# A change to a kernel

A Trainium2 kernel in Tile for eight cores. Each change is traced through the code before it is run; then its result is given, and at the end why.

## The inputs

From the reference program:

~~~python
kernel_name = 'mk_prb_d2_jaxref_r8_2454fa'
~~~

The reference program's inputs, by name, type and shape, before any split over the cores:

~~~text
L0_attn_x: bfloat16 [2, 1024, 128]
L0_attn_Wq: bfloat16 [128, 1024]
L0_attn_bq: bfloat16 [1024]
L0_attn_Wkv: bfloat16 [128, 256]
L0_attn_bkv: bfloat16 [256]
L0_attn_Wo: bfloat16 [1024, 128]
L0_ffn_router_w: bfloat16 [128, 14]
L0_ffn_w1: bfloat16 [14, 128, 256]
L0_ffn_b1: bfloat16 [14, 256]
L0_ffn_w2: bfloat16 [14, 256, 128]
L0_ffn_b2: bfloat16 [14, 128]
L1_attn_W_in: bfloat16 [128, 512]
L1_attn_W_delta: bfloat16 [256, 256]
L1_attn_b_delta: bfloat16 [256]
L1_attn_W_B: bfloat16 [256, 16]
L1_attn_W_C: bfloat16 [256, 16]
L1_attn_A_log: bfloat16 [256, 16]
L1_attn_D_param: bfloat16 [256]
L1_attn_W_out: bfloat16 [256, 128]
L1_ffn_gate_w: bfloat16 [8, 128]
L1_ffn_w1: bfloat16 [8, 512, 128]
L1_ffn_w2: bfloat16 [8, 128, 512]
~~~

## The kernel

This version passes the check below.

~~~python
import math
from contextlib import ExitStack
import numpy as np
import ml_dtypes
import concourse.bass as bass
from concourse import mybir
F32 = mybir.dt.float32
BF = mybir.dt.bfloat16
ALU = mybir.AluOpType
ACTF = mybir.ActivationFunctionType
AX = mybir.AxisListType
GROUPS = [list(range(8))]
ALL = ("core_a", "core_b", "hbm")
ORDERED = {mybir.EngineType.Activation, mybir.EngineType.DVE, mybir.EngineType.SP, mybir.EngineType.PE}
LNEXP = "natural_log_exp_and_others"
def input_shard_spec():
    return {
        "L0_attn_x": ("core_a", None, None),
        "L1_attn_W_delta": (None, ("core_b", "hbm")),
        "L1_attn_b_delta": (("core_b", "hbm"),),
        "L1_attn_A_log": (("core_b", "hbm"), None),
        "L1_attn_D_param": (("core_b", "hbm"),),
        "L1_ffn_w1": (ALL, None, None),
        "L1_ffn_w2": (ALL, None, None),
    }
def _tables():
    bf = ml_dtypes.bfloat16
    pos = np.arange(1024, dtype=np.float32)[:, None]
    inv = np.exp(-math.log(10000.0) * np.arange(0, 128, 2, dtype=np.float32) / 128)
    ang = pos * inv[None, :]
    pe = np.zeros((1024, 128), np.float32)
    pe[:, 0::2] = np.sin(ang)
    pe[:, 1::2] = np.cos(ang)
    peT = np.ascontiguousarray(pe.T)
    own = np.zeros((4, 128, 288), np.float32)
    for j in range(4):
        own[j, :, 0:256] = peT[:, j::4]
        own[j, :, 256:288] = np.arange(128)[:, None] <= 4 * np.arange(32)[None, :] + j
    mis = np.zeros((128, 248), np.float32)
    mis[:, 0:128] = np.eye(128)
    for d in range(8):
        mis[16 * d:16 * d + 16, 128 + 56 + d] = 1
    return dict(peT=peT.astype(bf), own=own.astype(bf), mis=mis.astype(bf))
def kernel(tc, ins, outs):
    nc = tc.nc
    T = {k: nc.inline_tensor(v, name="tab_" + k) for k, v in _tables().items()}
    V, S, G, PE = nc.vector, nc.scalar, nc.gpsimd, nc.tensor
    sy = nc.sync
    out = outs[0]
    cbd = [nc.dram_tensor(f"cbd{h}", [8 * 128], BF) for h in range(2)]
    ohd = nc.dram_tensor("ohd", [14 * 256], BF)
    with tc.tile_pool(name="w", bufs=1) as wp, tc.tile_pool(name="s", bufs=1) as sp, \
            tc.tile_pool(name="r", bufs=2) as rp, \
            tc.tile_pool(name="ps", bufs=5, space=bass.MemoryType.PSUM) as psp, \
            tc.tile_pool(name="pa", bufs=1, space=bass.MemoryType.PSUM) as pap:
        def ps(shape=(128, 512), dt=F32):
            return psp.tile(list(shape), dt, name="ps", tag="ps")
        main = ExitStack()
        main.enter_context(tc.block(name="main", schedule_with_timeline_sim=True))
        main.enter_context(tc.manual_schedule(engines=ORDERED))
        b_pe = PE.partition_id() // 4
        def table(name):
            tc.keep_in_program_order(S.preload_act_table_set(name))
        table(LNEXP)
        def load(name, shape, src, eng=None):
            t = wp.tile(list(shape), BF, name=name)
            (eng or sy).dma_start(out=t[:], in_=src)
            return t
        x = ins["L0_attn_x"]
        xk = wp.tile([128, 2, 4, 128], BF, name="xk")
        xkv = x[0, :, :].rearrange("(h p g) d -> h p g d", h=2, g=4)
        for h in range(2):
            sy.dma_start(out=xk[:, h, :, :], in_=xkv[h, :, :, :])
        mis = load("mis", (128, 248), T["mis"][:, :], S)
        rw = load("rw", (128, 14), ins["L0_ffn_router_w"][:, :], S)
        wkv = load("wkv", (128, 256), ins["L0_attn_Wkv"][:, :])
        wq = load("wq", (128, 1024), ins["L0_attn_Wq"][:, :])
        j_sy = sy.partition_id() % 4
        own = wp.tile([128, 288], BF, name="own")
        sy.dma_start(out=own[:], in_=T["own"][bass.ds(j_sy, 1), :, :])
        peT = load("peT", (128, 1024), T["peT"][:, :])
        w10 = load("w10", (128, 14, 256), ins["L0_ffn_w1"][:, :, :].rearrange("e d f -> d e f"))
        we1 = load("we1", (128, 4, 128), ins["L1_ffn_w1"][0, :, :].rearrange("(p c) d -> p c d", c=4))
        we2 = load("we2", (128, 512), ins["L1_ffn_w2"][0, :, :])
        bk = load("bk", (128, 1), ins["L0_attn_bkv"][0:128].rearrange("(d o) -> d o", o=1), G)
        bq = load("bq", (128, 8), ins["L0_attn_bq"][:].rearrange("(h d) -> d h", d=128), G)
        b1 = load("b1", (14, 256), ins["L0_ffn_b1"][:, :], G)
        b2 = load("b2", (14, 128), ins["L0_ffn_b2"][:, :], G)
        bv = load("bv", (128, 1), ins["L0_attn_bkv"][128:256].rearrange("(d o) -> d o", o=1), G)
        dpar = wp.tile([128, 1], BF, name="dpar")
        G.memset(dpar[:], 0.0)
        wout = wp.tile([128, 4, 128], BF, name="wout")
        wno = wp.tile([128, 2, 64], BF, name="wno")
        ident = mis[:, 0:128]
        mask = own[:, 256:288]
        eps = wp.tile([128, 1], F32, name="eps")
        V.memset(eps[:], 1e-5)
        nh = wp.tile([128, 1], F32, name="nh")
        V.memset(nh[:], -0.5)
        junk = wp.tile([128, 512], BF, name="junk")
        V.memset(junk[:], 0.0)
        warm = pap.tile([128, 512], F32, name="warm", tag="yp")
        for _ in range(8):
            PE.matmul(warm[:], lhsT=junk[:, 0:128], rhs=junk[:], start=True, stop=True)
        j_v = V.partition_id() % 4
        b_v = V.partition_id() // 4
        vv = sp.tile([128, 8, 132], BF, name="vv")
        V.memset(vv[:, :, 128:129], 1.0)
        identf = wp.tile([128, 128], F32, name="identf")
        G.tensor_copy(out=identf[:], in_=ident)
        rwf = sp.tile([128, 14], F32, name="rwf")
        G.tensor_copy(out=rwf[:], in_=rw[:])
        ohT = sp.tile([128, 256], BF, name="ohT")
        G.memset(ohT[:], 0.0)
        xo = sp.tile([128, 2, 128], BF, name="xo")
        bkf = sp.tile([128, 1], F32, name="bkf")
        G.tensor_copy(out=bkf[:], in_=bk[:])
        bvf = sp.tile([128, 1], F32, name="bvf")
        G.tensor_copy(out=bvf[:], in_=bv[:])
        bqf = sp.tile([128, 8], F32, name="bqf")
        G.tensor_copy(out=bqf[:], in_=bq[:])
        mvk = sp.tile([128, 2, 4, 2], F32, name="mvk")
        rsk = sp.tile([128, 2, 4], F32, name="rsk")
        kept = {}
        def once(name, shape, dt=F32):
            if name not in kept:
                kept[name] = sp.tile(shape, dt, name=name)
            return kept[name]
        def ln_stats(xs, mv, nm, gap=None):
            n = len(xs)
            st = once("st" + nm, [128, n, 6])
            for k in range(n):
                V.bn_stats(out=st[:, k, :], in_=xs[k])
            if gap:
                gap()
            for k in range(n):
                V.bn_aggr(out=mv[k], in_=st[:, k, :])
        def rstd_act(h):
            S.activation(out=rsk[:, h, :], in_=mvk[:, h, :, 1], func=ACTF.Ln, bias=eps[:, 0:1])
            S.activation(out=rsk[:, h, :], in_=rsk[:, h, :], func=ACTF.Exp, scale=-0.5)
        def ln_apply(o, xin, mean, rs, eng=V):
            eng.tensor_scalar(out=o, in0=xin, scalar1=mean, scalar2=rs, op0=ALU.subtract, op1=ALU.mult)
        xnk = sp.tile([128, 2, 4, 128], BF, name="xnk")
        xnT = sp.tile([128, 1024], BF, name="xnT")
        kT = sp.tile([128, 1024], BF, name="kT")
        xno = sp.tile([128, 2, 128], F32, name="xno")
        xnoTf = sp.tile([128, 2, 128], F32, name="xnoTf")
        xnoT = sp.tile([128, 256], BF, name="xnoT")
        def ln_norm(h, eng):
            for g in range(4):
                ln_apply(xnk[:, h, g, :], xk[:, h, g, :], mvk[:, h, g, 0:1], rsk[:, h, g:g + 1], eng)
        def ln_T(h):
            tp = ps((128, 4, 128), BF)
            for g in range(4):
                PE.transpose(tp[:, g, :], xnk[:, h, g, :], ident)
                if h == 0:
                    PE.matmul(warm[:, 0:128 if g < 3 else 512], lhsT=ident,
                              rhs=xnk[:, 0, 0 if g == 3 else g:g + 1, :].rearrange("p g d -> p (g d)"), start=True,
                              stop=True)
            o = xnT[:, h * 512:(h + 1) * 512].rearrange("d (p g) -> d g p", g=4)
            if h == 0:
                S.copy(out=o, in_=tp[:])
            else:
                V.tensor_copy(out=o, in_=tp[:])
        kps = {}
        def k_mm(h, eng):
            p = kps[h] = ps()
            sl = slice(h * 512, (h + 1) * 512)
            PE.matmul(p[:], lhsT=wkv[:, 0:128], rhs=xnT[:, sl], start=True, stop=eng is not S)
            if eng is S:
                PE.matmul(p[:], lhsT=ident, rhs=peT[:, sl], start=False, stop=True)
                S.activation(out=kT[:, sl], in_=p[:], func=ACTF.Identity, bias=bkf[:, 0:1])
        def k_out(h):
            sl = slice(h * 512, (h + 1) * 512)
            V.scalar_tensor_tensor(out=kT[:, sl], in0=kps[h][:], scalar=bkf[:, 0:1], in1=peT[:, sl], op0=ALU.add,
                                   op1=ALU.add)
        def v_mm(h):
            p = ps((128, 4, 128))
            for k in range(4):
                kb = 4 * h + k
                PE.matmul(p[:, k, :], lhsT=xnT[:, kb * 128:(kb + 1) * 128], rhs=wkv[:, 128:256], start=True, stop=True)
            S.copy(out=vv[:, 4 * h:4 * h + 4, 0:128], in_=p[:])
        qT = sp.tile([128, 8, 8, 32], BF, name="qT")
        def q_mm(hh, eng):
            p = ps((128, 2, 256))
            for k in range(2):
                h = hh * 2 + k
                PE.matmul(p[:, k, :], lhsT=wq[:, h * 128:(h + 1) * 128], rhs=xnoT[:], start=True, stop=eng is V)
                if eng is not V:
                    PE.matmul(p[:, k, :], lhsT=ident, rhs=own[:, 0:256], start=False, stop=True)
            for k in range(2):
                h = hh * 2 + k
                o = qT[:, h, :, :].rearrange("p g r -> p (g r)")
                if eng is V:
                    V.scalar_tensor_tensor(out=o, in0=p[:, k, :], scalar=bqf[:, h:h + 1], in1=own[:, 0:256],
                                           op0=ALU.add, op1=ALU.add)
                else:
                    S.activation(out=o, in_=p[:, k, :], func=ACTF.Identity, bias=bqf[:, h:h + 1])
        scale = 1.0 / math.sqrt(128)
        oT = sp.tile([128, 2, 8, 4, 32], BF, name="oT")
        zall = sp.tile([128, 4, 4], F32, name="zall")
        class Chunk:
            def __init__(self, c):
                self.c = c
                self.order = ([0, 1] if c > 1 else []) + [2 * c, 2 * c + 1] + list(range(2 if c > 1 else 0, 2 * c))
                self.left = {0: 0, 2: 0}
                for kb in self.order:
                    for blk in self.blocks(kb):
                        self.left[blk // 2 * 2] += 1
                self.seen = set()
                self.pend = []
                self.todo = list(self.order)
                self.oa = None
            def blocks(self, kb):
                return range(2 if kb == 2 * self.c + 1 else 0, 4)
            def score(self, n=1):
                c = self.c
                for _ in range(n):
                    kb = self.todo.pop(0)
                    off = 256 if kb == 2 * c + 1 else 0
                    p = ps()
                    PE.matmul(p[:, off:], lhsT=kT[:, kb * 128:(kb + 1) * 128],
                              rhs=qT[:, :, 2 * c + off // 256:2 * c + 2, :].rearrange("p h g r -> p g h r"),
                              start=True, stop=True)
                    pt = rp.tile([128, 512], BF, name="pt", tag="pt", bufs=8)
                    S.activation(out=pt[:, off:], in_=p[:, off:], func=ACTF.Exp, scale=scale)
                    if kb >= 2 * c:
                        v = pt[:, off:off + 256].rearrange("p (h r) -> p h r", h=8)
                        G.tensor_tensor(out=v, in0=v, in1=mask.unsqueeze(1).to_broadcast([128, 8, 32]), op=ALU.mult)
                    self.pend.append((kb, pt))
            def pv(self, n=1):
                if self.oa is None:
                    self.oa = pap.tile([128, 4, 256], F32, name="oa", tag="oa")
                for _ in range(n):
                    kb, pt = self.pend.pop(0)
                    for blk in self.blocks(kb):
                        bank = blk // 2 * 2
                        self.left[bank] -= 1
                        PE.matmul(self.oa[:, blk, 0:129], lhsT=pt[:, blk * 128:(blk + 1) * 128], rhs=vv[:, kb, 0:129],
                                  start=bank not in self.seen, stop=self.left[bank] == 0)
                        self.seen.add(bank)
            def norm(self):
                rz = rp.tile([128, 4, 1], F32, name="rz", tag="rz")
                V.reciprocal(out=rz[:], in_=self.oa[:, :, 128:129])
                self.on = rp.tile([128, 4, 128], BF, name="on", tag="on")
                V.tensor_tensor(out=self.on[:], in0=self.oa[:, :, 0:128], in1=rz[:].to_broadcast([128, 4, 128]),
                                op=ALU.mult)
                V.tensor_copy(out=zall[:, self.c, :], in_=self.oa[:, :, 128])
            def flip(self, eng=None):
                c = self.c
                p = ps((128, 4, 128), BF)
                for blk in range(4):
                    PE.transpose(p[:, blk, :], self.on[:, blk, :], ident)
                g0 = 2 * (c % 2)
                o = oT[:, c // 2, :, g0:g0 + 2, :].rearrange("p h g r -> p g h r")
                src = p[:].rearrange("p b (h r) -> p (b h) r", h=4).rearrange("p (g h) r -> p g h r", g=2)
                if eng is V:
                    for g in range(2):
                        V.tensor_scalar(out=o[:, g, :, :], in0=src[:, g, :, :], scalar1=bvf[:, 0:1], scalar2=None,
                                        op0=ALU.add)
                else:
                    S.activation(out=o, in_=src, func=ACTF.Identity, bias=bvf[:, 0:1])
        wr = sp.tile([128, 2], F32, name="wr")
        oh = sp.tile([128, 2, 14], F32, name="oh")
        ex = sp.tile([128, 2, 14], F32, name="ex")
        def route():
            lp = ps((128, 2, 14))
            for h in range(2):
                PE.matmul(lp[:, h, :], lhsT=xnoTf[:, h, :], rhs=rwf[:], start=h == 0, stop=h == 1)
            mx = sp.tile([128, 2, 1], F32, name="mx")
            V.reduce_max(out=mx[:], in_=lp[:], axis=AX.X)
            V.tensor_tensor(out=oh[:], in0=lp[:], in1=mx[:].to_broadcast([128, 2, 14]), op=ALU.is_ge)
            V.tensor_tensor(out=ex[:], in0=lp[:], in1=mx[:].to_broadcast([128, 2, 14]), op=ALU.subtract)
        def route_w():
            sm = sp.tile([128, 2], F32, name="sm")
            for h in range(2):
                S.activation(out=ex[:, h, :], in_=ex[:, h, :], func=ACTF.Exp, accum_out=sm[:, h:h + 1])
            return sm
        def route_T():
            op = ps((14, 2, 128))
            for h in range(2):
                PE.transpose(op[:, h, :], oh[:, h, :], identf[:])
            V.tensor_copy(out=ohT[0:14, :], in_=op[:].rearrange("p a b -> p (a b)"))
        msk = [sp.tile([128, 7, 256], BF, name=f"msk{k}") for k in range(2)]
        xm = [sp.tile([128, 7, 256], BF, name=f"xm{k}") for k in range(2)]
        def load_msk(k):
            sy.dma_start(out=msk[k][:].rearrange("p e t -> p (e t)"),
                         in_=ohd[1792 * k:1792 * k + 1792].rearrange("(o f) -> o f", o=1).to_broadcast([128, 1792]))
        hid = []
        def masks_pe(e, n):
            p = ps((128, 2, 256))
            for k in range(n):
                PE.matmul(p[:, k, :], lhsT=mis[:, e + k:e + k + 1].to_broadcast([128, 128]), rhs=ohT[:], start=True,
                          stop=True)
            V.tensor_tensor(out=xm[0][:, e:e + n, :], in0=p[:, 0:n, :],
                            in1=xnoT[:].unsqueeze(1).to_broadcast([128, n, 256]), op=ALU.mult)
        def masks(k, lo, n):
            V.tensor_tensor(out=xm[k][:, lo:lo + n, :], in0=msk[k][:, lo:lo + n, :],
                            in1=xnoT[:].unsqueeze(1).to_broadcast([128, n, 256]), op=ALU.mult)
        def ffn0_in(e):
            if not hid:
                hid.append(pap.tile([128, 2, 256], F32, name="hid", tag="yp"))
            for c in range(2):
                PE.matmul(hid[0][:, c, :], lhsT=w10[:, e, c::2], rhs=xm[e // 7][:, e % 7, :], start=(e + c == 0),
                          stop=(e + c == 14))
        def ffn0_bias():
            for c in range(2):
                PE.matmul(hid[0][:, c, :], lhsT=b1[:, c::2], rhs=ohT[0:14, :], start=False, stop=False)
        gm = [[sp.tile([128, 14, 128], BF, name=f"gm{c}{h}") for h in range(2)] for c in range(2)]
        gt = sp.tile([128, 2, 256], BF, name="gt")
        def ffn0_act():
            S.activation(out=gt[:], in_=hid[0][:], func=ACTF.Gelu)
        def ffn0_mask(c, h, ks=(0, 1)):
            sl = slice(h * 128, (h + 1) * 128)
            for k in ks:
                V.tensor_tensor(out=gm[c][h][:, 7 * k:7 * k + 7, :], in0=msk[k][:, :, sl],
                                in1=gt[:, c, sl].unsqueeze(1).to_broadcast([128, 7, 128]), op=ALU.mult)
        x1 = sp.tile([128, 2, 128], F32, name="x1")
        xn1Tf = sp.tile([128, 2, 128], F32, name="xn1Tf")
        xw = [128, 129]
        xn1T = [sp.tile([128, xw[h]], BF, name=f"xn1T{h}") for h in range(2)]
        xall = [sp.tile([128, 8, xw[h]], BF, name=f"xall{h}") for h in range(2)]
        xas = {}
        sms = {}
        def x1_moe(h, c, es=range(14)):
            if c + es[0] == 0:
                xas[h] = pap.tile([128, 128], F32, name="xmoe", tag="yp")
            p = xas[h]
            for e in es:
                PE.matmul(p[:], lhsT=gm[c][h][:, e, :], rhs=w20[:, e, c, :], start=(e == 0 and c == 0), stop=False)
            if c + es[-1] == 14:
                PE.matmul(p[:], lhsT=ohT[0:14, h * 128:(h + 1) * 128], rhs=b2[:], start=False, stop=True)
        def x1_wo(h):
            pw = pap.tile([128, 128], F32, name="xwo", tag="oa") if h else ps((128, 128))
            for k in range(8):
                PE.matmul(pw[:], lhsT=oT[:, h, k, :, :].rearrange("p g r -> p (g r)"), rhs=wo[:, k, :],
                          start=(k == 0), stop=(k == 7))
            xa = rp.tile([128, 128], F32, name="xa", tag="xa")
            sms[h] = (xa, pw)
        def x1_sum(h, gap=None):
            xa, pw = sms[h]
            V.tensor_tensor(out=xa[:], in0=pw[:], in1=xo[:, h, :], op=ALU.add)
            if gap:
                gap()
            V.scalar_tensor_tensor(out=x1[:, h, :], in0=xas[h][:], scalar=wr[:, h:h + 1], in1=xa[:],
                                   op0=ALU.mult, op1=ALU.add)
        def x1_norm(h, between=None, gap=None):
            mv = once(f"mvx{h}", [128, 2])
            if gap:
                gap()
            ln_stats([x1[:, h, :]], [mv[:]], f"x{h}", gap)
            if gap:
                gap()
            rs = once(f"rsx{h}", [128, 1])
            V.tensor_scalar(out=rs[:], in0=mv[:, 1:2], scalar1=1e-5, scalar2=None, op0=ALU.add)
            G.tensor_tensor(out=rs[:], in0=rs[:], in1=nh[:], op=ALU.pow)
            if between:
                between()
            xn = rp.tile([128, 128], F32, name="xn1", tag="xn1")
            ln_apply(xn[:], x1[:, h, :], mv[:, 0:1], rs[:, 0:1])
            xas[h] = xn
        def x1_send(h):
            tp = ps((128, 128))
            PE.transpose(tp[:], xas[h][:], identf[:])
            if h == 0:
                V.tensor_copy(out=xn1T[h][:, 0:128], in_=tp[:])
            else:
                S.copy(out=xn1T[h][:, 0:128], in_=tp[:])
            with tc.collective(replica_groups=GROUPS, shared_outs=[xall[h][:]], sems=1) as cc:
                (recv,) = cc.sems
                cc.remote_dma_broadcast_einops(xall[h][:], xn1T[h][:], remote_sem=recv, repeat="R p f -> S p R f")
                cc.wait_inc(recv, 16, acquire=[xall[h][:]])
            S.copy(out=xn1Tf[:, h, :], in_=tp[:])
        zin = sp.tile([128, 16], F32, name="zin")
        ones = sp.tile([128, 1], BF, name="ones")
        G.memset(ones[:], 1.0)
        flag = sp.tile([1, 1], mybir.dt.int32, name="flag")
        def guard_count():
            z = zall[:].rearrange("p a b -> p (a b)")
            G.tensor_scalar(out=zin[:], in0=z, scalar1=1e-30, scalar2=None, op0=ALU.is_gt)
            V.scalar_tensor_tensor(out=zin[:], in0=z, scalar=1e30, in1=zin[:], op0=ALU.is_lt, op1=ALU.mult,
                                   accum_out=xn1T[1][:, 128:129])
        def guard_sum():
            p = ps((1, 8))
            PE.matmul(p[:], lhsT=ones[:], rhs=xall[1][:, :, 128], start=True, stop=True)
            bad = sp.tile([1, 8], F32, name="bad")
            tot = sp.tile([1, 1], F32, name="tot")
            S.activation(out=bad[:], in_=p[:], func=ACTF.Copy, scale=-1.0, bias=2048.0, accum_out=tot[:])
            S.copy(out=flag[:], in_=tot[:])
        def attention_by_max():
            mrow = rp.tile([128, 128], F32, name="xa", tag="xa")
            mbig = rp.tile([128, 128], F32, name="xn1", tag="xn1")
            mk = rp.tile([128, 4, 32], BF, name="mk", tag="mk")
            V.tensor_copy(out=mk[:], in_=mask.unsqueeze(1).to_broadcast([128, 4, 32]))
            mp = ps((128, 128), BF)
            PE.transpose(mp[:], mk[:].rearrange("p h r -> p (h r)"), ident)
            V.tensor_copy(out=mrow[:], in_=mp[:])
            V.tensor_scalar(out=mbig[:], in0=mrow[:], scalar1=1.0, scalar2=3e38, op0=ALU.subtract, op1=ALU.mult)
            for blk in range(8):
                nk = (blk + 1) * 128
                parts = [(lo, min(512, nk - lo)) for lo in range(0, nk, 512)]
                for hq in range(2):
                    qb = rp.tile([128, 4, 32], BF, name="mk", tag="mk")
                    V.tensor_copy(out=qb[:], in_=qT[:, 4 * hq:4 * hq + 4, blk, :])
                    m2 = rp.tile([128, 2], F32, name="m2", tag="m2")
                    sc = []
                    for k, (lo, n) in enumerate(parts):
                        p = ps()
                        PE.matmul(p[:, 0:n], lhsT=qb[:].rearrange("p h r -> p (h r)"), rhs=kT[:, lo:lo + n], start=True,
                                  stop=True)
                        t = rp.tile([128, 512], F32, name="th", tag="a", bufs=5)
                        V.tensor_copy(out=t[:, 0:n], in_=p[:, 0:n])
                        if lo + n == nk:
                            V.tensor_tensor(out=t[:, n - 128:n], in0=t[:, n - 128:n], in1=mrow[:], op=ALU.mult)
                            V.tensor_tensor(out=t[:, n - 128:n], in0=t[:, n - 128:n], in1=mbig[:], op=ALU.add)
                        V.reduce_max(out=m2[:, k:k + 1], in_=t[:, 0:n], axis=AX.X)
                        sc.append(t)
                    m = m2[:, 0:1]
                    if len(parts) == 2:
                        V.tensor_tensor(out=m, in0=m, in1=m2[:, 1:2], op=ALU.max)
                    o = ps((128, 132))
                    for k, (lo, n) in enumerate(parts):
                        V.tensor_scalar(out=sc[k][:, 0:n], in0=sc[k][:, 0:n], scalar1=m, scalar2=None, op0=ALU.subtract)
                        e = rp.tile([128, 512], BF, name="pt", tag="pt", bufs=8)
                        S.activation(out=e[:, 0:n], in_=sc[k][:, 0:n], func=ACTF.Exp, scale=scale)
                        ep = ps((128, 4, 128), BF)
                        for i in range(n // 128):
                            PE.transpose(ep[:, i, :], e[:, i * 128:(i + 1) * 128], ident)
                        et = rp.tile([128, 512], BF, name="pt", tag="pt", bufs=8)
                        V.tensor_copy(out=et[:, 0:n], in_=ep[:, 0:n // 128, :].rearrange("p a b -> p (a b)"))
                        for i in range(n // 128):
                            PE.matmul(o[:, 0:129], lhsT=et[:, i * 128:(i + 1) * 128], rhs=vv[:, lo // 128 + i, 0:129],
                                      start=(lo + i == 0), stop=(lo + (i + 1) * 128 == nk))
                    rz = rp.tile([128, 1], F32, name="sm1", tag="sm1")
                    V.reciprocal(out=rz[:], in_=o[:, 128:129])
                    w = rp.tile([128, 128], BF, name="mk", tag="mk")
                    V.tensor_scalar(out=w[:], in0=o[:, 0:128], scalar1=rz[:, 0:1], scalar2=None, op0=ALU.mult)
                    wp_ = ps((128, 128), BF)
                    PE.transpose(wp_[:], w[:], ident)
                    S.activation(out=oT[:, blk // 4, 4 * hq:4 * hq + 4, blk % 4, :],
                                 in_=wp_[:].rearrange("p (h r) -> p h r", h=4), func=ACTF.Identity, bias=bvf[:, 0:1])
        def again():
            for d in (st, m1, hts, xas, sms, gst):
                d.clear()
            attention_by_max()
            for h in range(2):
                x1_moe(h, 0)
                x1_moe(h, 1)
                x1_wo(h)
                x1_sum(h)
                x1_norm(h)
                x1_send(h)
                gate_a(h)
                gate_b(h)
                gate_c(h)
                gate_d(h)
                moe_in(h)
                moe_rep(h)
                moe_xc(h)
                for e in range(8):
                    moe_l1(h, e)
                    moe_l2(h, e)
                moe_out(h)
            for h in range(2):
                pre_u(h)
                pre_uo(h)
                pre_delta(h)
                pre_bc(h)
                pre_du(h)
                pre_d(h)
                for i in range(8):
                    spread(h, i)
                    tile_a(h, i)
                    tile_b(h, i)
                    tile_scan(h, i)
                    if i:
                        tile_y(h, i - 1)
                tile_c(h, 7)
                tile_y(h, 7)
                mamba_out(h)
                final_mm(h)
                final_add(h)
        wall = sp.tile([128, 8, 1024], BF, name="wall")
        def expert_T():
            wtp = ps((128, 8, 128), BF)
            for c in range(4):
                PE.transpose(wtp[:, c, :], we1[:, c, :], ident)
            for c in range(4):
                PE.transpose(wtp[:, 4 + c, :], we2[:, c::4], ident)
            return wtp
        def send_experts(wtp):
            wt = sp.tile([128, 1024], BF, name="wt")
            wtpf = wtp[:].rearrange("p a b -> p (a b)")
            V.tensor_copy(out=wt[:], in_=wtpf)
            with tc.collective(replica_groups=GROUPS, shared_outs=[wall[:]], sems=1, stream="w") as cc:
                (recv,) = cc.sems
                cc.remote_dma_broadcast_einops(wall[:], wt[:], remote_sem=recv, repeat="R p f -> S p R f")
                cc.wait_inc(recv, 16, acquire=[wall[:]])
        nA = sp.tile([128, 8], F32, name="nA")
        winh = sp.tile([128, 256], BF, name="winh")
        wnoh = sp.tile([128, 2, 64], BF, name="wnoh")
        wbr = sp.tile([128, 2, 8, 16], BF, name="wbr")
        wcr = sp.tile([128, 2, 8, 16], BF, name="wcr")
        dD = sp.tile([128, 64], BF, name="dD")
        sel = sp.tile([64, 64, 16], BF, name="sel")
        self_ = sel[:].rearrange("p d n -> p (d n)")
        bdlf = sp.tile([64, 1], F32, name="bdlf")
        def ssm_consts():
            G.tensor_copy(out=bdlf[:], in_=bdl[:])
            S.activation(out=nA[:], in_=alog[:], func=ACTF.Exp)
            G.tensor_scalar(out=winh[:], in0=win[:], scalar1=0.5, scalar2=None, op0=ALU.mult)
            G.tensor_scalar(out=wnoh[:], in0=wno[:], scalar1=0.5, scalar2=None, op0=ALU.mult)
            G.tensor_copy(out=wbr[:], in_=wb[:].unsqueeze(2).to_broadcast([128, 2, 8, 16]))
            G.tensor_copy(out=wcr[:], in_=wc[:].unsqueeze(2).to_broadcast([128, 2, 8, 16]))
            G.tensor_tensor(out=dD[:], in0=mis[:, 0:64], in1=dpar[:, 0:1].to_broadcast([128, 64]), op=ALU.mult)
            G.tensor_scalar(out=nA[:], in0=nA[:], scalar1=-1.0, scalar2=None, op0=ALU.mult)
        G.tensor_copy(out=sel[:], in_=mis[0:64, 0:64].unsqueeze(2).to_broadcast([64, 64, 16]))
        st = {}
        def pre_u(h, mid=()):
            rhs = xall[h][:, :, 0:128].rearrange("p (b j) q -> p b q j", b=2)[:, bass.ds(b_pe, 1), :, :].rearrange(
                "p o q j -> p (o q) j")
            uT = rp.tile([128, 2, 512], BF, name="uT", tag="uT")
            uo = rp.tile([128, 512], BF, name="uo", tag="uo")
            if h == 1:
                table("silu_and_others")
            pm = []
            for c in range(3):
                p = ps()
                w = winh if h == 0 else win
                wn = wnoh if h == 0 else wno
                lw = w[:, c * 128:(c + 1) * 128] if c < 2 else wn[:].rearrange("p a b -> p (a b)")
                PE.matmul(p[:], lhsT=lw, rhs=rhs, start=True, stop=True)
                pm.append(p)
            o = [uT[:, 0, :], uT[:, 1, :], uo[:]]
            th = []
            for c in range(3):
                if h == 1:
                    S.activation(out=o[c], in_=pm[c][:], func=ACTF.Silu)
                else:
                    th.append(rp.tile([128, 512], F32, name="th", tag="a", bufs=5))
                    S.activation(out=th[c][:], in_=pm[c][:], func=ACTF.Tanh)
            for f in mid:
                f()
            if h == 0:
                def half(c):
                    V.scalar_tensor_tensor(out=o[c], in0=th[c][:], scalar=1.0, in1=pm[c][:], op0=ALU.add, op1=ALU.mult)
                half(0)
                half(1)
                st[h, "uo"] = lambda: half(2)
            table("softplus" if h == 0 else LNEXP)
            st[h] = dict(uo=uo, uT=uT, hs={})
        def pre_uo(h):
            if h == 0:
                st[h, "uo"]()
        def pre_delta(h, mid=None):
            s = st[h]
            pd = ps()
            for c in range(2):
                PE.matmul(pd[0:64, :], lhsT=wdl[:, c, :], rhs=s["uT"][:, c, :], start=(c == 0), stop=(c == 1))
            if mid:
                mid()
            if h == 0:
                s["dd"] = rp.tile([64, 2, 512], BF, name="dd", tag="dd")
                S.activation(out=s["dd"][:, 0, :], in_=pd[0:64, :], func=ACTF.Softplus, bias=bdlf[:, 0:1])
                table("exp_and_others")
                return
            e = rp.tile([64, 512], F32, name="spe", tag="spe", bufs=1)
            V.tensor_scalar(out=e[:], in0=pd[0:64, :], scalar1=bdl[:, 0:1], scalar2=40.0, op0=ALU.add, op1=ALU.min)
            S.activation(out=e[:], in_=e[:], func=ACTF.Exp)
            S.activation(out=e[:], in_=e[:], func=ACTF.Ln, bias=1.0)
            s["e"], s["pd"] = e, pd
        def pre_bc(h, qs=(0, 1)):
            s = st[h]
            if "bc" not in s:
                s["bc"] = rp.tile([128, 2, 512], BF, name="bc", tag="bc")
            bc = s["bc"]
            for q in qs:
                w = (wbr, wcr)[q]
                p = ps()
                for c in range(2):
                    PE.matmul(p[:], lhsT=w[:, c, :, :].rearrange("p a b -> p (a b)"), rhs=s["uT"][:, c, :],
                              start=(c == 0), stop=(c == 1))
                S.copy(out=bc[:, q, :], in_=p[:])
        def pre_d0(h):
            s = st[h]
            if h == 0:
                return
            s["dd"] = rp.tile([64, 2, 512], BF, name="dd", tag="dd")
            V.scalar_tensor_tensor(out=s["dd"][:, 0, :], in0=s["pd"][0:64, :], scalar=bdl[:, 0:1], in1=s["e"][:],
                                   op0=ALU.add, op1=ALU.max)
        def pre_d1(h):
            s = st[h]
            V.tensor_tensor(out=s["dd"][:, 1, :], in0=s["dd"][:, 0, :], in1=s["uo"][0:64, :], op=ALU.mult)
            s["dr"] = {}
        def pre_du(h):
            pre_d0(h)
            pre_d1(h)
        def spread(h, i):
            s = st[h]
            if i < 2:
                for k in range(2):
                    p = ps()
                    PE.matmul(p[:], lhsT=self_[:, i * 128:(i + 1) * 128], rhs=s["dd"][:, k, :], start=True, stop=True)
                    if k == 0:
                        a = rp.tile([128, 512], F32, name="a", tag="a", bufs=5)
                        S.activation(out=a[:], in_=p[:], func=ACTF.Exp, scale=nA[:, i:i + 1])
                        s[i] = a
                    else:
                        s["dr"][i] = p
            else:
                dr = rp.tile([128, 2, 512], BF, name="dr", tag="drt", bufs=8)
                s["dr"][i] = dr
                sy.dma_start(out=dr[:], in_=s["dd"][8 * i:8 * i + 8, :, :].rearrange("d k t -> d (k t)").unsqueeze(
                    1).to_broadcast([8, 16, 1024]))
        def pre_d(h):
            yp = pap.tile([128, 512], F32, name="yp", tag="yp")
            PE.matmul(yp[64:128, :], lhsT=dD[:], rhs=st[h]["uo"][:], start=True, stop=False)
            st[h]["yp"] = yp
        def tile_a(h, i):
            s = st[h]
            if i not in s:
                a = rp.tile([128, 512], F32, name="a", tag="a", bufs=5)
                S.activation(out=a[:], in_=s["dr"][i][:, 0, :], func=ACTF.Exp, scale=nA[:, i:i + 1])
                s[i] = a
        def tile_b(h, i):
            s = st[h]
            bb = rp.tile([128, 512], BF, name="bb", tag="bb", bufs=4)
            if i < 2:
                V.tensor_tensor(out=bb[:], in0=s["dr"][i][:], in1=s["bc"][:, 0, :], op=ALU.mult)
            else:
                G.tensor_tensor(out=bb[:], in0=s["dr"][i][:, 1, :], in1=s["bc"][:, 0, :], op=ALU.mult)
            s[i] = (s[i], bb)
        def tile_scan(h, i, mid=None):
            s = st[h]
            a, bb = s[i]
            hs = rp.tile([128, 512], BF, name="hs", tag="hs", bufs=9)
            V.tensor_tensor_scan(out=hs[:], data0=a[:], data1=bb[:],
                                 initial=0.0 if h == 0 else st[0]["hs"][i][:, 511:512], op0=ALU.mult, op1=ALU.add)
            s["hs"][i] = hs
            if mid:
                mid()
            if i:
                tile_c(h, i - 1)
        def tile_c(h, i):
            s = st[h]
            hc = rp.tile([128, 512], BF, name="hc", tag="hc", bufs=5)
            (G if i in (2, 4, 5, 6) else V).tensor_tensor(out=hc[:], in0=s["hs"][i][:], in1=s["bc"][:, 1, :], op=ALU.mult)
            s[i] = hc
        def busy(n, t=junk):
            w = ps()
            for _ in range(n):
                PE.matmul(w[:], lhsT=ident, rhs=t[:], start=True, stop=True)
        def tile_y(h, i, keep=0):
            if keep:
                busy(keep, st[h][i])
            PE.matmul(st[h]["yp"][64:128, :], lhsT=mis[:, 128 + 56 - 8 * i:128 + 120 - 8 * i], rhs=st[h][i][:],
                      start=False, stop=(i == 7))
        ys = [sp.tile([128, 8, 128], BF, name=f"ys{h}") for h in range(2)]
        yr = [sp.tile([128, 8, 128], BF, name=f"yr{h}") for h in range(2)]
        for h in range(2):
            G.memset(ys[h][64:128, :, :], 0.0)
        def mamba_out(h):
            s = st[h]
            V.tensor_tensor(out=ys[h][64:128, :, :].rearrange("p (b j) q -> p b q j", b=2)[:, bass.ds(b_v, 1), :, :].rearrange(
                "p o q j -> p (o q) j"),
                            in0=s["yp"][64:128, :].rearrange("p (q j) -> p q j", j=4),
                            in1=s["uo"][64:128, :].rearrange("p (q j) -> p q j", j=4), op=ALU.mult)
            with tc.collective(replica_groups=GROUPS, shared_outs=[yr[h][64:128, :, :]], sems=1) as cc:
                (recv,) = cc.sems
                inc = cc.remote_dma_broadcast_einops(yr[h][64:128, :, :], ys[h][64:128, :, :], remote_sem=recv,
                                                     rearrange="R P S F -> S P R F")
                cc.wait_inc(recv, inc, acquire=[yr[h][64:128, :, :]])
        cbT = [sp.tile([8, 128], BF, name=f"cbT{h}") for h in range(2)]
        cbr = [sp.tile([128, 8, 128], BF, name=f"cbr{h}") for h in range(2)]
        gwf = sp.tile([128, 8], F32, name="gwf")
        gst = {}
        def gate_w():
            gp = ps((128, 8), BF)
            PE.transpose(gp[:], gw[:], mis[0:8, 0:8])
            S.copy(out=gwf[:], in_=gp[:])
        def gate_a(h):
            lp = ps((128, 8))
            PE.matmul(lp[:], lhsT=xn1Tf[:, h, :], rhs=gwf[:], start=True, stop=True)
            lg = rp.tile([128, 8], F32, name="lg", tag="lg")
            S.copy(out=lg[:], in_=lp[:])
            gst[h] = lg
        def gate_ops(h):
            lg = gst[h]
            t8 = rp.tile([128, 8], F32, name="t8", tag="t8")
            ge = rp.tile([128, 8], F32, name="ge", tag="ge")
            sm = rp.tile([128, 1], F32, name="sm1", tag="sm1")
            V.max(out=t8[:], in_=lg[:])
            yield
            V.tensor_scalar(out=ge[:], in0=lg[:], scalar1=t8[:, 1:2], scalar2=None, op0=ALU.is_ge)
            yield
            V.tensor_scalar(out=lg[:], in0=lg[:], scalar1=t8[:, 0:1], scalar2=None, op0=ALU.subtract)
            S.activation(out=lg[:], in_=lg[:], func=ACTF.Exp)
            yield
            V.tensor_tensor(out=ge[:], in0=ge[:], in1=lg[:], op=ALU.mult)
            yield
            V.reduce_sum(out=sm[:], in_=ge[:], axis=AX.X)
            yield
            V.reciprocal(out=sm[:], in_=sm[:])
            yield
            V.tensor_scalar(out=ge[:], in0=ge[:], scalar1=sm[:, 0:1], scalar2=None, op0=ALU.mult)
            gst[h] = (ge, lg)
            yield
        def gate_b(h):
            gst[h, "ops"] = gate_ops(h)
            for _ in range(3):
                next(gst[h, "ops"])
        def gate(h):
            next(gst[h, "ops"])
        def gate_c(h):
            for _ in gst[h, "ops"]:
                pass
        def gate_d(h):
            op = ps((8, 128))
            PE.transpose(op[:], gst[h][0][:], identf[:])
            S.copy(out=cbT[h][:], in_=op[:])
        xc = [sp.tile([128, 8, 128], BF, name=f"xc{h}") for h in range(2)]
        def moe_in(h):
            sy.dma_start(out=cbd[h][:].rearrange("(e t) -> e t", e=8), in_=cbT[h][:])
        def moe_rep(h):
            sy.dma_start(out=cbr[h][:].rearrange("p e t -> p (e t)"),
                         in_=cbd[h][:].rearrange("(o f) -> o f", o=1).to_broadcast([128, 1024]))
        def moe_xc(h):
            V.tensor_tensor(out=xc[h][:], in0=cbr[h][:], in1=xn1T[h][:, 0:128].unsqueeze(1).to_broadcast([128, 8, 128]),
                            op=ALU.mult)
        m1 = {}
        hts = {}
        def moe_l1(h, e):
            p = ps((128, 4, 128))
            for c in range(4):
                PE.matmul(p[:, c, :], lhsT=wall[:, e, c * 128:(c + 1) * 128], rhs=xc[h][:, e, :], start=True, stop=True)
            ht = rp.tile([128, 4, 128], BF, name="ht", tag="ht", bufs=3)
            S.activation(out=ht[:], in_=p[:], func=ACTF.Relu)
            hts[h, e] = ht
        def moe_l2(h, e):
            if h not in m1:
                m1[h] = ps((128, 128)) if h else pap.tile([128, 4, 256], F32, name="m1", tag="oa")
                if not h:
                    m1[h] = m1[h][:, 0, 0:128]
            for c in range(4):
                PE.matmul(m1[h] if not h else m1[h][:], lhsT=hts[h, e][:, c, :], rhs=wall[:, e, 512 + c * 128:512 + (c + 1) * 128],
                          start=(e == 0 and c == 0), stop=(e == 7 and c == 3))
        base = sp.tile([128, 2, 128], F32, name="base")
        on = sp.tile([128, 2, 128], BF, name="own_out")
        oall = [sp.tile([128, 8, 128], BF, name=f"oall{h}") for h in range(2)]
        def moe_out(h):
            V.tensor_tensor(out=base[:, h, :], in0=m1[h] if not h else m1[h][:], in1=x1[:, h, :], op=ALU.add)
        ov = out[:, :, :].rearrange("b (h q j) d -> h q b j d", h=2, j=4)
        fin = {}
        def final_mm(h):
            fin[h] = p = ps((128, 128))
            for r in range(8):
                PE.matmul(p[:], lhsT=yr[h][64:128, r, :], rhs=wout[64:128, r % 4, :], start=(r == 0), stop=(r == 7))
        def final_add(h):
            V.tensor_tensor(out=on[:, h, :], in0=fin[h][:], in1=base[:, h, :], op=ALU.add)
            with tc.collective(replica_groups=GROUPS, shared_outs=[oall[h][:]], sems=1, stream="w") as cc:
                (recv,) = cc.sems
                cc.remote_dma_broadcast_einops(oall[h][:], on[:, h, :], remote_sem=recv, repeat="R p f -> S p R f")
                cc.wait_inc(recv, 16, acquire=[oall[h][:]])
            for b in range(2):
                (S if b * h else sy).dma_start(out=ov[h, :, b, :, :], in_=oall[h][:, 4 * b:4 * b + 4, :])
        def fill(n):
            w = pap.tile([128, 512], F32, name="warm", tag="yp")
            for _ in range(n):
                PE.matmul(w[:], lhsT=junk[:, 0:128], rhs=junk[:], start=True, stop=True)
        mvo = sp.tile([128, 2, 2], F32, name="mvo")
        rso = sp.tile([128, 2], F32, name="rso")
        for h in range(2):
            ln_stats([xk[:, h, g, :] for g in range(4)], [mvk[:, h, g, :] for g in range(4)], f"k{h}")
            rstd_act(h)
        V.tensor_copy(out=mvo[:], in_=mvk[:, :, bass.ds(j_v, 1), :].rearrange("p h o s -> p h (o s)"))
        ln_norm(0, V)
        ln_T(0)
        V.tensor_copy(out=rso[:], in_=rsk[:, :, bass.ds(j_v, 1)].rearrange("p h o -> p (h o)"))
        tpos = []
        for k in range(2):
            ln_apply(xno[:, k, :], xk[:, k, bass.ds(j_v, 1), :].rearrange("p o d -> p (o d)"), mvo[:, k, 0:1],
                     rso[:, k:k + 1])
            tpo = ps((128, 128))
            PE.transpose(tpo[:], xno[:, k, :], identf[:])
            tpos.append(tpo)
        PE.matmul(warm[:], lhsT=ident, rhs=xnk[:, 0, :, :].rearrange("p g d -> p (g d)"), start=True, stop=True)
        for k in range(2):
            V.tensor_copy(out=xnoTf[:, k, :], in_=tpos[k][:])
        for k in range(2):
            S.copy(out=xnoT[:, k * 128:(k + 1) * 128], in_=tpos[k][:])
        ln_norm(1, G)
        route()
        V.tensor_copy(out=xo[:], in_=xk[:, :, bass.ds(j_v, 1), :].rearrange("p h o d -> p h (o d)"))
        k_mm(0, S)
        route_T()
        sy.dma_start(out=ohd[:].rearrange("(e t) -> e t", e=14), in_=ohT[0:14, :])
        sy.dma_start(out=dpar[0:64, :], in_=ins["L1_attn_D_param"][:].rearrange("(d o) -> d o", o=1))
        win = load("win", (128, 256), ins["L1_attn_W_in"][:, 0:256])
        for k in range(2):
            sy.dma_start(out=wno[:, k, :], in_=ins["L1_attn_W_in"][:, bass.ds(j_sy * 64 + 256 * k, 64)])
        load_msk(1)
        load_msk(0)
        w20 = load("w20", (128, 14, 2, 128), ins["L0_ffn_w2"][:, :, :].rearrange("e (p c) d -> p e c d", c=2))
        wo = load("wo", (128, 8, 128), ins["L0_attn_Wo"][:, :].rearrange("(h d) e -> d h e", d=128))
        wdl = load("wdl", (128, 2, 64), ins["L1_attn_W_delta"][:, :].rearrange("(c k) m -> k c m", c=2))
        bdl = load("bdl", (64, 1), ins["L1_attn_b_delta"][:].rearrange("(d o) -> d o", o=1))
        wb = load("wb", (128, 2, 16), ins["L1_attn_W_B"][:, :].rearrange("(c k) m -> k c m", c=2))
        wc = load("wc", (128, 2, 16), ins["L1_attn_W_C"][:, :].rearrange("(c k) m -> k c m", c=2))
        alog = load("alog", (128, 8), ins["L1_attn_A_log"][:, :].rearrange("(i d) n -> (d n) i", i=8))
        sy.dma_start(out=wout[64:128, :, :], in_=ins["L1_attn_W_out"][:, :].rearrange("(j k) m -> k j m", j=4))
        gw = load("gw", (8, 128), ins["L1_ffn_gate_w"][:, :])
        c0, c1, c2, c3 = Chunk(0), Chunk(1), Chunk(2), Chunk(3)
        sm = route_w()
        q_mm(0, S)
        masks_pe(0, 2)
        masks_pe(2, 2)
        q_mm(1, V)
        masks_pe(4, 2)
        ffn0_in(0)
        ffn0_in(1)
        q_mm(2, S)
        masks_pe(6, 1)
        ffn0_in(2)
        ffn0_in(3)
        q_mm(3, V)
        v_mm(0)
        for e in range(4, 7):
            ffn0_in(e)
        ln_T(1)
        c0.score(2)
        c1.score(2)
        k_mm(1, None)
        ffn0_bias()
        V.reciprocal(out=wr[:], in_=sm[:])
        masks(1, 0, 3)
        masks(1, 3, 4)
        k_out(1)
        c1.score(1)
        ffn0_in(7)
        c1.score(1)
        table("gelu_and_others")
        ffn0_in(8)
        ffn0_in(9)
        c0.pv(2)
        c0.norm()
        for e in range(10, 14):
            ffn0_in(e)
        ffn0_act()
        table("exp_and_others")
        c1.pv(4)
        c0.flip()
        c2.score(2)
        ffn0_mask(0, 0)
        c1.norm()
        x1_moe(0, 0)
        ffn0_mask(1, 0)
        c1.flip()
        c2.score(1)
        x1_moe(0, 1)
        x1_wo(0)
        v_mm(1)
        c2.score(1)
        x1_sum(0)
        c2.score(2)
        c3.score(1)
        c2.pv(4)
        x1_norm(0, lambda: ffn0_mask(0, 1, (0,)))
        ffn0_mask(0, 1, (1,))
        c3.score(1)
        c2.pv(2)
        x1_send(0)
        c2.norm()
        c3.score(2)
        wtp = expert_T()
        c3.score(2)
        send_experts(wtp)
        ssm_consts()
        c2.flip(V)
        c3.pv(2)
        gate_w()
        c3.score(1)
        c3.pv(1)
        c3.score(1)
        ffn0_mask(1, 1)
        c3.pv(3)
        gate_a(0)
        c3.pv(2)
        gate_b(0)
        pre_u(0, (c3.norm,))
        x1_moe(1, 0)
        c3.flip(V)
        x1_moe(1, 1, range(7))
        pre_delta(0)
        x1_moe(1, 1, range(7, 14))
        x1_wo(1)
        pre_uo(0)
        pre_d1(0)
        for i in range(2, 5):
            spread(0, i)
        x1_sum(1, lambda: gate(0))
        pre_bc(0, (0,))
        spread(0, 0)
        def rest0():
            pre_bc(0, (1,))
            tile_b(0, 0)
            gate_d(0)
            moe_in(0)
        x1_norm(1, rest0, lambda: gate(0))
        guard_count()
        x1_send(1)
        spread(0, 1)
        for i in range(5, 8):
            spread(0, i)
        moe_rep(0)
        busy(3)
        tile_scan(0, 0)
        tile_b(0, 1)
        tile_a(0, 2)
        tile_b(0, 2)
        gate_a(1)
        gst[1, "ops"] = gate_ops(1)
        tile_a(0, 3)
        tile_b(0, 3)
        pre_d(0)
        busy(4)
        tile_scan(0, 1, lambda: gate(1))
        gate(1)
        gate(1)
        tile_a(0, 4)
        tile_b(0, 4)
        gate(1)
        tile_scan(0, 2, lambda: gate(1))
        gate(1)
        pre_u(1)
        busy(4)
        tile_scan(0, 3)
        gate(1)
        def gate1():
            gate_d(1)
            moe_in(1)
        pre_delta(1, gate1)
        moe_rep(1)
        busy(3)
        moe_xc(0)
        tile_a(0, 5)
        tile_b(0, 5)
        moe_l1(0, 0)
        tile_scan(0, 4)
        tile_y(0, 0)
        tile_a(0, 6)
        tile_b(0, 6)
        pre_du(1)
        for i in range(2, 8):
            spread(1, i)
        pre_bc(1, (0,))
        moe_l1(0, 1)
        moe_l2(0, 0)
        tile_scan(0, 5)
        tile_y(0, 1)
        tile_a(0, 7)
        tile_b(0, 7)
        pre_bc(1, (1,))
        spread(1, 0)
        moe_l1(0, 2)
        moe_l2(0, 1)
        tile_y(0, 2)
        tile_scan(0, 6)
        spread(1, 1)
        tile_y(0, 3)
        moe_l1(0, 3)
        moe_l2(0, 2)
        tile_scan(0, 7)
        tile_a(1, 2)
        tile_b(1, 2)
        moe_l1(0, 4)
        moe_l2(0, 3)
        tile_y(0, 4)
        tile_b(1, 0)
        tile_b(1, 1)
        tile_c(0, 7)
        tile_scan(1, 0)
        tile_a(1, 3)
        tile_b(1, 3)
        moe_xc(1)
        tile_y(0, 5)
        tile_y(0, 6)
        moe_l1(0, 5)
        moe_l2(0, 4)
        tile_y(0, 7)
        steps = [(0, 6), (0, 7)] + [(1, e) for e in range(8)]
        l2 = [(0, 5)]
        def moe_step():
            if steps:
                moe_l1(*steps[0])
                l2.append(steps.pop(0))
            if len(l2) > 1 or (l2 and not steps):
                moe_l2(*l2.pop(0))
        for i in range(1, 8):
            if i < 5:
                tile_a(1, i + 3)
                tile_b(1, i + 3)
            if i < 6:
                moe_step()
            if i == 2:
                pre_d(1)
            if i > 2:
                tile_y(1, i - 3)
            tile_scan(1, i)
            if i < 6:
                moe_step()
            if i == 1:
                mamba_out(0)
            if i == 4:
                moe_out(0)
            if i == 6:
                final_mm(0)
        tile_c(1, 7)
        final_add(0)
        tile_y(1, 5)
        while l2:
            moe_step()
        tile_y(1, 6)
        tile_y(1, 7)
        mamba_out(1)
        moe_out(1)
        guard_sum()
        final_mm(1)
        final_add(1)
        main.close()
        fv = nc.values_load(flag[0:1, 0:1], min_val=0, max_val=16384)
        with tc.If(fv > 0):
            again()
~~~

## The check

Each version is built for the chip and then run in the instruction-level simulator with its race detector on. The run must end, and the outputs must be finite and agree with the reference within bounds. A version can fail by a data race, a semaphore race, a deadlock, NaN or inf, wrong values, a read of memory that it has not written, or a refusal by the build. The simulator fills memory that was never written with NaN and refuses most reads of bytes that still belong to an earlier tile. Tile gives a tile its slot at its first write; tiles of one tag take their slots in the order in which the code first writes them, while other ready work may be reordered; a deadlock over slots is found when the kernel is built.

## Change 1, to the kernel above

~~~diff
--- before.py
+++ after.py
@@ -460,7 +460,6 @@
                 for e in range(8):
                     moe_l1(h, e)
                     moe_l2(h, e)
-                moe_out(h)
             for h in range(2):
                 pre_u(h)
                 pre_uo(h)
@@ -738,25 +737,19 @@
             hts[h, e] = ht
         def moe_l2(h, e):
             if h not in m1:
-                m1[h] = ps((128, 128)) if h else pap.tile([128, 4, 256], F32, name="m1", tag="oa")
-                if not h:
-                    m1[h] = m1[h][:, 0, 0:128]
+                m1[h] = ps((128, 128))[:] if h else pap.tile([128, 4, 256], F32, name="m1", tag="oa")[:, 0, 0:128]
             for c in range(4):
-                PE.matmul(m1[h] if not h else m1[h][:], lhsT=hts[h, e][:, c, :], rhs=wall[:, e, 512 + c * 128:512 + (c + 1) * 128],
-                          start=(e == 0 and c == 0), stop=(e == 7 and c == 3))
-        base = sp.tile([128, 2, 128], F32, name="base")
+                PE.matmul(m1[h], lhsT=hts[h, e][:, c, :], rhs=wall[:, e, 512 + c * 128:512 + (c + 1) * 128],
+                          start=(e == 0 and c == 0), stop=False)
         on = sp.tile([128, 2, 128], BF, name="own_out")
         oall = [sp.tile([128, 8, 128], BF, name=f"oall{h}") for h in range(2)]
-        def moe_out(h):
-            V.tensor_tensor(out=base[:, h, :], in0=m1[h] if not h else m1[h][:], in1=x1[:, h, :], op=ALU.add)
         ov = out[:, :, :].rearrange("b (h q j) d -> h q b j d", h=2, j=4)
         fin = {}
         def final_mm(h):
-            fin[h] = p = ps((128, 128))
             for r in range(8):
-                PE.matmul(p[:], lhsT=yr[h][64:128, r, :], rhs=wout[64:128, r % 4, :], start=(r == 0), stop=(r == 7))
+                PE.matmul(m1[h], lhsT=yr[h][64:128, r, :], rhs=wout[64:128, r % 4, :], start=False, stop=(r == 7))
         def final_add(h):
-            V.tensor_tensor(out=on[:, h, :], in0=fin[h][:], in1=base[:, h, :], op=ALU.add)
+            V.tensor_tensor(out=on[:, h, :], in0=m1[h], in1=x1[:, h, :], op=ALU.add)
             with tc.collective(replica_groups=GROUPS, shared_outs=[oall[h][:]], sems=1, stream="w") as cc:
                 (recv,) = cc.sems
                 cc.remote_dma_broadcast_einops(oall[h][:], on[:, h, :], remote_sem=recv, repeat="R p f -> S p R f")
@@ -876,24 +869,24 @@
         send_experts(wtp)
         ssm_consts()
         c2.flip(V)
+        gate_w()
         c3.pv(2)
-        gate_w()
         c3.score(1)
+        gate_a(0)
         c3.pv(1)
         c3.score(1)
+        gate_b(0)
         ffn0_mask(1, 1)
         c3.pv(3)
-        gate_a(0)
-        c3.pv(2)
-        gate_b(0)
-        pre_u(0, (c3.norm,))
+        pre_u(0, (lambda: c3.pv(2),))
         x1_moe(1, 0)
+        x1_moe(1, 1, range(7))
+        c3.norm()
+        pre_delta(0)
+        pre_uo(0)
         c3.flip(V)
-        x1_moe(1, 1, range(7))
-        pre_delta(0)
         x1_moe(1, 1, range(7, 14))
         x1_wo(1)
-        pre_uo(0)
         pre_d1(0)
         for i in range(2, 5):
             spread(0, i)
@@ -999,30 +992,27 @@
             if i < 5:
                 tile_a(1, i + 3)
                 tile_b(1, i + 3)
-            if i < 6:
-                moe_step()
             if i == 2:
                 pre_d(1)
             if i > 2:
                 tile_y(1, i - 3)
+            if i < 6:
+                moe_step()
             tile_scan(1, i)
-            if i < 6:
+            if i < 5:
                 moe_step()
             if i == 1:
                 mamba_out(0)
-            if i == 4:
-                moe_out(0)
-            if i == 6:
+            if i == 5:
                 final_mm(0)
         tile_c(1, 7)
-        final_add(0)
         tile_y(1, 5)
-        while l2:
-            moe_step()
         tile_y(1, 6)
         tile_y(1, 7)
+        final_add(0)
         mamba_out(1)
-        moe_out(1)
+        while l2 or steps:
+            moe_step()
         guard_sum()
         final_mm(1)
         final_add(1)
~~~

### Trace

1. Hunks, in order.
- `again()`: `moe_out(h)` is dropped from the first loop over `h`. Buffers touched are `m1[h]` (tag "oa" for h=0, "ps" for h=1), `x1` and `base`.
- `moe_l2`: `m1[h]` becomes a view in both cases. Its matmuls now all use `stop=False`.
- `base`, `moe_out` and the `fin` tile go. `final_mm` accumulates into `m1[h]` with `start=False`, and `final_add` reads `m1[h]` and `x1`.
- Main body, first reorder: `gate_w`, `gate_a(0)` and `gate_b(0)` move up; two `c3.pv` steps move into `pre_u(0)`; `c3.norm`, `pre_delta(0)` and `pre_uo(0)` move; `c3.flip(V)` comes later. The PSUM tags are "ps", "oa" and "yp".
- Main tail: one `moe_step` of i=5 is dropped, `final_mm(0)` moves from i=6 to i=5, `final_add(0)` moves after `tile_y(1, 7)`, and the drain loop becomes `while l2 or steps`.

2. Is every `moe_l2(0, e)` issued before `final_mm(0)`? Start: `steps` = (0,6),(0,7),(1,0)..(1,7) and `l2` = [(0,5)].
- Step 1 does l1(0,6), l2(0,5). Step 2 does l1(0,7), l2(0,6). Step 3 does l1(1,0), l2(0,7). Step 4 does l1(1,1), l2(1,0).
- i=1..4 run two steps each, and i=5 runs one: nine in all.
- Step 3 falls in i=2, so `m1[0]` holds its eight experts well before `final_mm(0)` at i=5.
- After nine steps, `steps` = [(1,7)] and `l2` = [(1,6)]. The drain does l1(1,7), l2(1,6), and then l2(1,7). `final_mm(1)` follows that, so the count is right.

3. Is the accumulation legal? `start` is set only at e=0, c=0. The remaining 31 expert matmuls add, and the eight `final_mm` matmuls add with `start=False`. The page on PSUM in the Trainium skill says that a matmul without `first_mm` accumulates where the bit is set, and that only another `first_mm` in that bank clears it. `m1[0]` lies in its own "oa" tile and `m1[1]` in its own "ps" bank, and no other group writes those banks meanwhile. `yr[h][64:128]` and `wout[64:128]` both start at partition 64, as they did before. `final_add` has one PSUM input and one SBUF input (`x1`), within the limit of one PSUM tensor input for VectorE. Values come out as MoE + Mamba + x1, the same sum.

4. Do the chunk-3 moves keep their data? The scores of `c3` are 1, 1, 2, 2, 1, 1 = 8, and `pv` takes 2, 1, 3, then 2 in `mid`, also 8. At `pv(3)` all eight are scored, so `pend` never runs short. `c3.norm()` follows the last `pv`, and `c3.flip(V)` follows the norm. `gate_a(0)` reads `gwf`, written by `gate_w()` two calls earlier, and `xn1Tf[:, 0, :]`, written in `x1_send(0)`. `gate_b(0)` takes three yields, and the later `gate(0)` calls continue the same generator. These close.

5. Slots of "ps" in that stretch: `pre_u(0)` holds three (`pm`), `pre_delta(0)` takes a fourth, `pre_uo(0)` reads `pm[2]` and frees it, and only then does `flip` take one. Five suffice. `x1_wo(1)` asks for "oa" after `c3.norm` has read `c3.oa`. No cycle there.

6. Main body, tag "oa" (`bufs=1`): the order is c0..c3 `oa`, then `xwo` in `x1_wo(1)`, then `m1[0]`. `xwo` is last read in `x1_sum(1)`, which precedes the first `moe_l2(0, 0)`. No "oa" tile follows `m1[0]` in the main body, so its longer life to `final_add(0)` costs nothing there. `m1[1]` holds one "ps" slot to `final_add(1)`, leaving four. `guard_sum` needs one. Fine.

7. `again()` is a second user of the same tags, and it is traced at build whether or not the flag is set. `m1.clear()` means new tiles. What frees "oa" there?
- h=0: `x1_wo(0)` uses `ps(...)`. `moe_l2(0, 0)` makes `m1[0]` with `tag="oa"` and writes it. Formerly `moe_out(0)` was its last reader, still inside h=0.
- h=1: `x1_wo(1)` runs `pap.tile([128, 128], F32, name="xwo", tag="oa") if h`, and its first matmul needs the only "oa" slot.
- Now the last accessors of `m1[0]` are `final_mm(0)` and `final_add(0)`, in the second loop over `h`, after the whole first loop.

8. Can the scheduler escape by running the second loop's h=0 work early?
- `final_mm(0)` reads `yr[0]`, filled by `mamba_out(0)`, which needs `pre_u(0)` and the tiles after it. `pre_u(0)` writes three `ps()` tiles.
- In code order, h=1 of the first loop writes "ps" tiles earlier, such as `tp` in `x1_send(1)`. First writes within one tag keep code order, so `pre_u(0)`'s tiles come after that `tp`.
- `tp` transposes `xas[1]`, the output of `x1_norm(1)`, which reads `x1[:, 1, :]`. That is written by `x1_sum(1)`, which reads `pw`, the tile waiting for "oa".

The cycle is: `xwo` waits for release of `m1[0]`; that waits for `final_add(0)`; that waits for `pre_u(0)`; that waits for `tp` in `x1_send(1)`; that waits for `xwo`. Nothing in it is a matter of timing.

9. Does `m1[0]` being a slice alter this? The view belongs to the tile `pap.tile([128, 4, 256], ...)`, and a tile's release depends on all accessors. The slot is the same, and one buffer exists.

10. Weighing: the main body closes in all places tried. The fallback path holds a slot cycle on every schedule, found when the kernel is built, before any simulated value exists. A build-time deadlock over "oa" is the forecast.

Verdict before the run: it deadlocks (chance of passing: 5 in 100).

### Result

The version deadlocked.

~~~text
concourse.bass_interp.DeadlockException: Deadlock detected!
Tile xwo_2189 (needed by I-2190, InstMatmult from kernel.py::336) is waiting for a slot of tag 'oa' of pool 'pa' (bufs=1); all of that tag's slots are held by m1_2077.
If the tiles on a line above must be live at the same time, raise bufs= for their tag or give some of them another tag.
Core 0, ins I-2191, InstMatmult from kernel.py::336 deadlocked waiting for instruction I-2190, InstMatmult from kernel.py::336 to start in instruction I-2191
Core 0, ins I-2192, InstMatmult from kernel.py::336 deadlocked waiting for instruction I-2191, InstMatmult from kernel.py::336 to start in instruction I-2192
Core 0, ins I-2199, InstTensorTensor from kernel.py::342 deadlocked waiting for instruction I-2197, InstMatmult from kernel.py::336 to complete in instruction I-2199
Core 0, ins I-2200, InstTensorScalarPtr from kernel.py::345 deadlocked waiting for instruction I-2199, InstTensorTensor from kernel.py::342 to complete in instruction I-2200
Core 0, ins I-2201, InstBNStats from kernel.py::133 deadlocked waiting for instruction I-2200, InstTenso
~~~

## Trying a fix

Steps 7 and 8 found it: xwo_2189, first needed by I-2190, waits for the one slot of tag 'oa' that m1_2077 holds. The repair chosen is to let xwo for h=1 come and go before m1[0] exists in again(), as the main body already does.

~~~diff
--- before.py
+++ after.py
@@ -458,4 +458,5 @@
                 moe_rep(h)
                 moe_xc(h)
+            for h in range(2):
                 for e in range(8):
                     moe_l1(h, e)
~~~

In again(), x1_wo(1) and x1_sum(1) now precede moe_l2(0, 0), so m1[0] takes "oa" last and may keep it until final_add(0). During the closing loop m1[1] holds one "ps" slot; pre_u needs three more and pre_delta one, which makes five at most. The xc, xn1T and x1 buffers are separate per half. A second fault in the moved main-body code, not reached in the cut message, remains the smaller risk. Chance of passing: 88 in 100.

The patched version passed the check.

The run confirms that the build completes and that the check passes; the patched version was not run on a chip. The patch cures the fault for the check and keeps the fused accumulation and every main-body move. In `again()` the expert work of h=0 is now written after both `x1_send` calls, giving up its place before h=1. Taking `xwo` from "ps" would be another place to mend; it was not tried. The result does not show whether the fallback arm ran.

## Why change 1 failed

The rule comes from the code and the slot order: with `bufs=1`, the last access to the tile that holds the slot must not depend on a tile that waits for that slot.

Before the change, `moe_out(0)` was the last reader of `m1[0]` in `again()`. It stood within h=0 of the first loop and depended on nothing of h=1, so the slot could come free for `xwo`.

On a chip. The build stops while the instructions are being ordered, so no program exists and nothing reaches a chip.

The trace in hindsight. Steps 7 and 8 decided the case, and they hold.

Step 4 says that `gwf` is "written by `gate_w()` two calls earlier". `c3.pv(2)` and `c3.score(1)` stand between, so `gate_w()` is three calls before `gate_a(0)`; the order still holds. Step 3 says that only another `first_mm` in the bank clears the bits. By the page on PSUM in the Trainium skill, a TensorE transpose of 1- or 2-byte elements clears them too. No such transpose writes the banks of `m1[0]` or `m1[1]` while they accumulate, so the conclusion stands. The other counts recount correctly: nine `moe_step` calls, eight scores, eight `pv`, 31 adding expert matmuls.

The result settles step 9: the sliced view still holds the one "oa" slot. The pass of the patched version, which leaves the main body as the change wrote it, bears out the conclusions of steps 2 to 6 there in the simulator.

To carry over. When a change lengthens a tile's life by moving its last access, list the later first writes under the same tag in every path that is built, the rarely taken fallback included. With `bufs=1`, check that none of them must come before that last access, and count the order of first writes within other tags among the dependences. With more slots, the same holds of the first write that has to wait for that tile's slot.
